# A change to a kernel

A Trainium2 kernel in raw Bass. Each change is traced through the code before it is run; then its result is given, and at the end why.

## The inputs

From the reference program:

~~~python
kernel_name = 'mk_conv_attn_hybrid_d2_conv_nhwc768_r4_8cf580'
~~~

The reference program's inputs, by name, type and shape:

~~~text
x: float32 [4, 16, 16, 192]
L0_conv_in_proj_w: float32 [192, 192]
L0_conv_conv_w: float32 [96, 1, 3, 3]
L0_conv_conv_b: float32 [96]
L0_conv_x_proj_w: float32 [4, 44, 96]
L0_conv_dt_projs_w: float32 [4, 96, 12]
L0_conv_dt_projs_b: float32 [4, 96]
L0_conv_A_logs: float32 [384, 16]
L0_conv_Ds: float32 [384]
L0_conv_out_norm_g: float32 [96]
L0_conv_out_norm_b: float32 [96]
L0_conv_out_proj_w: float32 [192, 96]
L1_attn_w_qkv: float32 [576, 192]
L1_attn_b_qkv: float32 [576]
L1_attn_w_proj: float32 [192, 192]
L1_attn_b_proj: float32 [192]
L1_attn_projection: float32 [64, 16]
L1_ffn_Wq: float32 [192, 192]
L1_ffn_bq: float32 [192]
L1_ffn_Wk: float32 [192, 192]
L1_ffn_bk: float32 [192]
L1_ffn_Wv: float32 [192, 192]
L1_ffn_bv: float32 [192]
L1_ffn_Wr: float32 [192, 12]
L1_ffn_br: float32 [12]
L1_ffn_Wo: float32 [192, 192]
L1_ffn_bo: float32 [192]
L1_ffn_ln_g: float32 [192]
L1_ffn_ln_b: float32 [192]
~~~

## The kernel

This version passes the check below. Parts that the changes do not touch are left out, as marked.

~~~python
from contextlib import ExitStack
import concourse.bass as bass
from concourse import mybir
F32 = mybir.dt.float32
BF16 = mybir.dt.bfloat16
ALU = mybir.AluOpType
ACT = mybir.ActivationFunctionType
AX_X = mybir.AxisListType.X
P = 128
IMAGES, SIDE, CH = 4, 16, 192
L = SIDE * SIDE
IMG = 2
WAYS = 2
TOK = WAYS * L
TILES = IMG * L // P
CK = CH // 2
DI, NS, RANK, DIRS = 96, 16, 12, 4
SN = 8
GRP = P // SN
GROUPS = DI // GRP
PARTS = NS // SN
UNITS = PARTS * GROUPS
PER_IMAGE = DIRS // WAYS
XROWS = RANK + 2 * NS
GN_SIZE = CH // 32
HEADS, HD, FEAT, TOPK = 12, 16, 64, 6
HPC = CK // HD
PAIRS = HEADS // 2
KERNEL_EPS = 0.001
PER_ROUND = TOPK // 2
RING = 4
SLOTS = 6
IN_SLOTS = 4
DECAY_SLOTS = 2
STATE_SLOTS = 4
CHUNK = 32
CHUNKS = DI // CHUNK
PER_CHUNK = CHUNK // GRP
BATCH = CHUNKS
Y_LAG = 4
SOFTPLUS_LINEAR = 40.0
SERIES_BELOW = 0.0025
LAG = 1
PRE_RAW, PRE_CLIP, PRE_EXP, PRE_SERIES, PRE_LN = -4, -3, -2, -1, -1
PRE_MAX, PRE_MAX_SERIES, PRE_INP = 0, 1, 2
FILL_B = (-4, 2)
SECOND_LATER = 3
AT_ROWS, AT_STEP, AT_REPEAT = 0, 3, (7, 13)
LOG_MAX = 82.0
CONST2 = 1 + HPC + TOPK
ONES = 14
BEHIND = (0, 0, 0, 0)
FIRST_STEP = 4
ADD_Y = 3
SCANS = IMAGES * PER_IMAGE
SLOT_COUNT = SCANS * UNITS
FINAL_RING = 8
ATTN_STEPS = (["yT", "yn", "gT", "o", "tn", "tT", "q0", "q1", "q2", "kv00", "kv01", "kv10", "kv11", "cx", "at", "aT",
               "p", "un", "hT", "lg", "cr"])
HEAD_STEPS = ["s0", "t0", "s1", "t1", "w"]
FFN_STEPS = ["wqk", "wv", "fq", "fk", "fv"] + HEAD_STEPS + ["fo", "rn"]
WEIGHT_STEPS = (["w_out", "w_pbd"] + [f"w_qk{i}{rc}{c}" for i in range(2) for rc in range(2) for c in range(2)]
                + ["w_v", "w_proj", "w_f0", "w_f1", "w_f2"])
PE_COST = {"q0": 2.4, "q1": 2.4, "q2": 2.4, "kv00": 2.3, "kv01": 2.3, "kv10": 2.3, "kv11": 2.3, "cx": 3, "at": 3.5, "wqk": 2,
           "wv": 2, "fq": 2.4, "fk": 1.6, "fv": 2, "o": 3, "p": 3, "lg": 4, "s0": 2.5, "s1": 2.5, "t0": 2.5, "t1": 2.5}
PE_COST_ELSE = 1.5
PE_ROOM = 4.0
FRONT_BESIDE = ((0, "conv0", 1), (1, "conv1", 1), (2, "conv2", 1), (3, "z", 0), (4, "silu", 1), (5, "z", 1), (6, "z", 2), (7, "z", 3),
                (9, "conv0", 2), (11, "conv1", 2), (13, "conv2", 2), (15, "silu", 2),
                (17, "conv0", 3), (19, "conv1", 3), (21, "conv2", 3), (23, "silu", 3))
WEIGHTS_AT = (8, 10, 12, 14, 16, 18, 20, 22, 24, 25, 26, 27, 29, 31, 33)
UNITS_AFTER = {step: 1 for step in ("gT", "tT", "q0", "q1", "q2", "kv00", "kv01", "kv10", "kv11", "cx", "aT", "hT", "wqk", "wv", "fq", "fk", "fv", "t0")}
UNITS_AFTER_ELSE = 2
NO_PRODUCT = {"yn", "tn", "un", "rn", "conv0", "conv1", "silu"}
def side_work():
    beside = [[] for _ in range(SLOT_COUNT)]
    for at, step, n in FRONT_BESIDE:
        beside[at].append((step, n))
    for at, step in zip(WEIGHTS_AT, WEIGHT_STEPS):
        beside[at].append((step, 0))
    steps = ATTN_STEPS + FFN_STEPS
    at = {step: i for i, step in enumerate(steps)}
    done = [0] * IMAGES
    def may_go(n):
        if done[n] == len(steps) or n and done[n - 1] < min(len(steps), done[n] + 1 + BEHIND[n]):
            return False
        if n and steps[done[n]] == "s0" and done[n - 1] <= at["w"]:
            return False
        return n < IMG or not (done[n] == at["tT"] and done[n - IMG] <= at["fv"] or done[n] == at["un"] and done[n - IMG] <= at["fo"])
# ... lines 90 to 111 left out
def products(step, n):
    if step in NO_PRODUCT:
        return []
    if step in WEIGHT_STEPS:
        return [step]
    if step == "conv2":
        return [f"conv_{n}"]
    if step in HEAD_STEPS:
        heads = [] if step == "w" else range(int(step[1]), TOPK, 2)
        return {"s": [f"s{n}{j}" for j in heads], "t": [f"pt{n}{j}" for j in heads], "w": [f"pv{n}", f"pd{n}"]}[step[0]]
    return [f"{step}_{n}"]
def preparing(u, at):
    n = (u - at) // UNITS + 1
    if u == max(0, at + SECOND_LATER - (at > PRE_INP)):
        return 1
    return n if (u - at) % UNITS == 0 and 1 < n < SCANS else None
def ring_plan():
    beside, rest = side_work()
    names = ["gm0", "w_in", "gv0", "w_xp", "w_dt", "xh_0", "gm1", "gv1", "w_alog", "w_fold", "xh_1", "xh_2", "xh_3", "d0"]
    for u in range(SLOT_COUNT):
        if preparing(u, PRE_RAW):
            names.append(f"d{preparing(u, PRE_RAW)}")
        for item in beside[u]:
            names += products(*item)
    early = len(names)
    for item in rest:
        names += products(*item)
    plan, held, turn = {}, [0] * FINAL_RING, 0
    for i, name in enumerate(names):
        at = turn % (RING if i < early else FINAL_RING)
        turn = turn + 1 if i + 1 != early else 0
        plan[name] = (i, at, held[at])
        held[at] += 1
    return plan
def hybrid_kernel(nc, x, in_proj_w, conv_w, conv_b, x_proj_w, dt_w, dt_b, A_logs, Ds, norm_g, norm_b, out_proj_w,
# ... lines 147 to 150 left out
    with ExitStack() as ctx:
        ctx.enter_context(nc.allow_non_contiguous_dma(reason="small parameter vectors"))
        def sb(name, shape, dt=F32):
            return ctx.enter_context(nc.sbuf_tensor(name, shape, dt))
        def shared(name, *tenants):
            def words(shape, dt):
                n = 1
                for d in shape[1:]:
                    n *= d
                return n * (2 if dt == BF16 else 4) // 4
# ... lines 161 to 171 left out
                        ap = ap.rearrange(f"p ({' '.join(dims)}) -> p {' '.join(dims)}",
                                          **{d: shape[1 + i] for i, d in enumerate(dims)})
                    views.append(ap)
            return views
        def sem(name):
            return ctx.enter_context(nc.semaphore(name))
        step_rows = nc.dram_tensor("step_rows", [2, DI, 2 * TOK], F32, kind="Internal").ap()
        c_rows = nc.dram_tensor("c_rows", [2, PARTS, SN, TOK], F32, kind="Internal").ap()
        b_bc = [ctx.enter_context(nc.psum_tensor(f"b_bc{i}", [P, TOK], F32)) for i in range(PARTS)]
        drv = ctx.enter_context(nc.psum_tensor("drv", [P, TOK], F32))
        y_acc = ctx.enter_context(nc.psum_tensor("y_acc", [P, TOK], F32))
        banks = [ctx.enter_context(nc.psum_tensor(f"ring{i}", [P, TOK], F32)) for i in range(RING)]
        banks += b_bc + [drv, y_acc]
        def bank(name):
            return banks[ring[name][1]]
# ... lines 187 to 234 left out
        cT = [cT0, sb("cT1", [CK + 1, L])]
        c_rep = sb("c_rep", [P, PARTS, TOK])
        in_rep = sb("in_rep", [P, IN_SLOTS, 2, TOK])
        pre_w = sb("pre_w", [DI, DIRS, DI + NS])
        w_b = sb("w_b", [DI, DIRS, PARTS, P])
        spl = sb("spl", [DI, TOK])
        spe = sb("spe", [DI, TOK])
        sps = sb("sps", [DI, TOK])
        step2 = sb("step2", [DI + NS, 2, TOK])
        sel_m = sb("sel_m", [CK, IMG, 2, TOPK, HD])
        sel_u = sb("sel_u", [CK, IMG, 2, TOPK, HD])
        xs = sb("xs", [DI, IMAGES, WAYS, L])
        ao = sb("ao", [P, TILES, CH])
        res = sb("res", [P, TILES, CH])
        inv_den = sb("inv_den", [CK, L])
# ... lines 250 to 259 left out
        decay = sb("decay", [P, 2, DECAY_SLOTS, WAYS, L])
        state = sb("state", [P, STATE_SLOTS, TOK])
        outp = sb("outp", [P, SLOTS, TOK])
# ... lines 263 to 278 left out
        nmax = sb("nmax", [P, PER_ROUND, 2])
        one_of = sb("one_of", [P, 2, 2, HD])
        gn_banks = [b_bc[0], b_bc[1], drv, y_acc]
        S = {n: sem("s_" + n) for n in (
            "w_in w_op w_xp w_alog w_small w_gb w_qkv w_proj w_ffn w_wo w_bo zeroed const const2 ones ident filled repl small neg_a "
            "gn_turned gn_stats gn_agg gn_dev gn_var gn_eps gn_rsqrt gn_bias xn padded z_kept gate_e gate_s conv conv_e taps minus_cb xs0 xs "
            "a_exp raw c_kept step_kept b_there sp_t sp_s sp_l sp_max sp_in sp_exp sp_ln step decay drive state outp y_mm y_ev y_part "
            "stat_y agg_y eps_y rsqrt_y norm_y gate stat_t agg_t eps_t rsqrt_t neg_t shift_t norm_t query key ctx_lo a_rec att "
            "stat_u agg_u eps_u rsqrt_u neg_u shift_u norm_u router_in prob_max prob weighed logit_eq rank slot_of vals val_rows hot sel "
            "stat_r agg_r eps_r rsqrt_r norm_r wsel_zero fin"
        ).split()}
        S["outd"] = [sem(f"s_outd{b}") for b in range(IMG)]
        S["x"] = [sem(f"s_x{n}") for n in range(IMAGES)]
# ... lines 292 to 295 left out
        def fetched(eng, name):
            eng.wait_ge(S["filled"], ring[name][0] + 1)
        def reuse(eng, name):
            _, at, held = ring[name]
            if held:
                eng.wait_ge(free[at], held)
        def taken(eng, name):
            eng.wait_ge(freed(name), ring[name][2] + 1)
        def freed(name):
            return free[ring[name][1]]
        def round_of(n, j):
            return j // 2, n * TOPK + j % 2 * PER_ROUND + j // 2
        def round_before(n, j):
            return (n, j - 1) if j % 2 else (n - 1, j + 1) if n else None
        def gated(eng, n):
            if n:
                taken(eng, f"conv_{n}")
            else:
                eng.wait_ge(S["xs0"], 1)
        def unit(u):
            n, g = u // UNITS, u % UNITS
            third, q = g % GROUPS % CHUNKS, g % GROUPS // CHUNKS
            return n // PER_IMAGE, n % PER_IMAGE, g // GROUPS, PER_CHUNK * third + q
        block = ctx.enter_context(nc.Block())
        @block.sync
        def _(sp):
# ... lines 322 to 326 left out
            for i in range(PARTS):
                rows = DIRS * GROUPS
                sp.dma_start(alog[i * rows:(i + 1) * rows, :].rearrange("g (c s) -> g c s", s=SN),
                             A_logs.rearrange("(g c) n -> g c n", c=GRP)[:, :, i * SN:(i + 1) * SN]).then_inc(S["w_alog"], 16)
            sp.dma_start(cw[:], conv_w.rearrange("c a y x -> c (a y x)")).then_inc(S["w_small"], 16)
            sp.dma_start(cb[:, 0:1], conv_b.rearrange("(c a) -> c a", a=1)).then_inc(S["w_small"], 16)
# ... lines 333 to 348 left out
            sp.dma_start(wr[CK:CK + 1, 1, :], br.rearrange("(a c) -> a c", a=1)).then_inc(S["w_wo"], 16)
            sp.dma_start(wo[:], Wo.rearrange("(o p) c -> p o c", p=CK)).then_inc(S["w_wo"], 16)
            for i in range(IMG):
                sp.dma_start(wos[i][CK:CK + 1, :], bo.rearrange("(a c) -> a c", a=1)).then_inc(S["w_bo"], 16)
            def keep_c(n):
                taken(sp, f"d{n}")
                sp.dma_start(c_rows[n % 2].rearrange("i s t -> (i s) t"), step2[DI:, 0, :]).then_inc(S["c_kept"], 16)
            def repeat_c(n, i):
                sp.wait_ge(S["c_kept"], 16 * (n + 1))
                if n:
                    sp.wait_ge(S["outp"], UNITS * (n - 1) + GROUPS * (i + 1))
                sp.dma_start(c_rep[:, i, :], c_rows[n % 2, i].unsqueeze(0).to_broadcast([GRP, SN, TOK])).then_inc(S["c_there"][i], 16)
            def keep_step(n):
                sp.wait_ge(S["step"], n + 1)
                if n >= 2:
                    sp.wait_ge(S["decay"], UNITS * (n - 1))
                sp.dma_start(step_rows[n % 2], step2[0:DI, :, :].rearrange("p a t -> p (a t)")).then_inc(S["step_kept"], 16)
            def repeat_step(u):
                _, _, _, g = unit(u)
                n = u // UNITS
                if u % UNITS == 0:
                    sp.wait_ge(S["step_kept"], 16 * (n + 1))
                if u >= IN_SLOTS:
                    sp.wait_ge(S["decay"], u - IN_SLOTS + 1)
                    sp.wait_ge(S["drive"], u - IN_SLOTS + 1)
                rows = step_rows[n % 2, GRP * g:GRP * (g + 1), :]
                sp.dma_start(in_rep[:, u % IN_SLOTS, :, :].rearrange("p a t -> p (a t)"),
                             rows.unsqueeze(1).to_broadcast([GRP, SN, 2 * TOK])).then_inc(S["in_there"][u % IN_SLOTS], 16)
            keep_c(0)
            keep_step(0)
            for u in range(2):
                repeat_step(u)
            for i in range(PARTS):
                repeat_c(0, i)
            for u in range(2, IN_SLOTS):
                repeat_step(u)
            for u in range(SLOT_COUNT):
                n, at = u // UNITS + 1, u % UNITS
                later = SECOND_LATER if n == 1 else 0
                if n < SCANS and at == AT_ROWS + later:
                    keep_c(n)
                if n < SCANS and at == AT_STEP + later:
                    keep_step(n)
                if n < SCANS and at == AT_REPEAT[0]:
                    repeat_c(n, 0)
                if n > 1 and at == AT_REPEAT[1] - UNITS:
                    repeat_c(n - 1, 1)
                if u + IN_SLOTS < SLOT_COUNT:
                    repeat_step(u + IN_SLOTS)
# ... lines 398 to 404 left out
        def _(pool):
# ... lines 406 to 433 left out
            def inv_sqrt(dst, src, ready, count, done):
                pool.wait_ge(S[ready], count)
                g.tensor_tensor(dst, src, neg_half[0:dst.shape[0], 0:dst.shape[1]], ALU.pow).then_inc(S[done], 1)
# ... lines 437 to 449 left out
            def orders(n):
                gated(pool, n)
                g.tensor_copy(xs[:, n, 1, :].rearrange("p (x y) -> p x y", x=SIDE),
                              xs[:, n, 0, :].rearrange("p (y x) -> p x y", x=SIDE)).then_inc(S["xs"], 1)
            def series(n):
                pool.wait_ge(S["sp_exp"], n + 1)
                pool.wait_ge(S["sp_max"], n)
                g.tensor_scalar(sps[:], spe[:], -0.5, 1.0, ALU.mult, ALU.add).then_inc(S["sp_t"], 1)
                pool.wait_ge(S["sp_t"], n + 1)
                g.tensor_tensor(sps[:], sps[:], spe[:], ALU.mult).then_inc(S["sp_s"], 1)
            def pre_inp(n):
                pool.wait_ge(S["sp_max"], n + 1)
                pool.wait_ge(S["xs"], n // PER_IMAGE + 1)
                g.tensor_tensor(step2[0:DI, 1, :], step2[0:DI, 0, :], xs[:, n // PER_IMAGE, :, :].rearrange("p e l -> p (e l)"),
                                ALU.mult).then_inc(S["step"], 1)
            def weigh(u):
                _, _, part, c16 = unit(u)
                if u % GROUPS == 0:
                    pool.wait_ge(S["c_there"][part], 16 * (u // UNITS + 1))
                pool.wait_ge(S["state"], u + 1)
                if u >= SLOTS:
                    pool.wait_ge(S["y_mm"], u - SLOTS + 1)
                g.tensor_tensor(outp[:, u % SLOTS, :], state[:, u % STATE_SLOTS, :], c_rep[:, part, :],
                                ALU.mult).then_inc(S["outp"], 1)
            def side(step, n):
                h, b = n // IMG, n % IMG
# ... lines 476 to 478 left out
                for at, (tag, where, eps) in enumerate((("y", "yT", 1e-5), ("t", "o", 1e-5), ("u", "p", 1e-5), ("r", "fo", 1e-12))):
                    if step == where:
                        pool.wait_ge(S["agg_" + tag], 2 * (n + 1))
                        g.tensor_scalar(mv[:, at, ts, 1], mv[:, at, ts, 1], eps, None, ALU.add).then_inc(S["eps_" + tag], 1)
                        inv_sqrt(rs[:, at, ts], mv[:, at, ts, 1], "eps_" + tag, n + 1, "rsqrt_" + tag)
                        if tag in "tu":
                            g.tensor_scalar(mv[:, at, ts, 0], mv[:, at, ts, 0], -1.0, None, ALU.mult).then_inc(S["neg_" + tag], 1)
                            pool.wait_ge(S["neg_" + tag], n + 1)
                            pool.wait_ge(S["rsqrt_" + tag], n + 1)
                            g.tensor_tensor(mv[:, at, ts, 0], mv[:, at, ts, 0], rs[:, at, ts], ALU.mult).then_inc(S["shift_" + tag], 1)
                if step[0] == "q":
                    i = 2 * int(step[1])
                    taken(pool, f"{step}_{n}")
                    g.tensor_scalar(qp[:, i:i + 2, b * L:(b + 1) * L], qp[:, i:i + 2, b * L:(b + 1) * L], KERNEL_EPS, None, ALU.add).then_inc(S["query"], 1)
                if step[:2] == "kv":
                    t, j, w = 2 * b + int(step[2]), int(step[3]), HPC * FEAT
                    taken(pool, f"{step}_{n}")
                    g.tensor_scalar(kp[:, t, j * w:(j + 1) * w], kp[:, t, j * w:(j + 1) * w], KERNEL_EPS, None, ALU.add).then_inc(S["key"], 1)
                if step == "yn":
                    pool.wait_ge(S["norm_y"], 3 * (n + 1))
                    g.tensor_tensor(yn[:, ts, :], yn[:, ts, :], z[:, n, :, :], ALU.mult).then_inc(S["gate"], 1)
                if step == "rn":
                    pool.wait_ge(S["norm_r"], 4 * (n + 1))
                    g.tensor_tensor(res[:, ts, :], res[:, ts, :], x_tok[:, 2 * n:2 * n + 2, :], ALU.add).then_inc(S["fin"], 1)
            orders(0)
            for u in range(SLOT_COUNT):
# ... lines 505 to 518 left out
        def _(act):
            a = nc.scalar
            def evac(name, *copies):
                fetched(act, name)
                for dst, src in copies:
                    ins = a.copy(dst, src)
                ins.then_inc(freed(name), 1)
# ... lines 526 to 532 left out
            def group_normed(n):
                for c in range(2):
                    s = 2 * n + c
                    a.activation(xnT[:, c, n * L:(n + 1) * L], gn_banks[n][0:CK, c * L:(c + 1) * L],
                                 ACT.Identity, bias=gbi[:, s:s + 1], scale=grs[:, s:s + 1]).then_inc(S["xn"], 1)
            def pad(n):
                act.wait_ge(S["const"], 8)
                evac(f"xh_{n}", (xpad[:, n, 1:SIDE + 1, 1:SIDE + 1],
                                 bank(f"xh_{n}")[0:DI, 0:L].rearrange("p (y x) -> p y x", y=SIDE)))
            def front(step, n):
# ... lines 543 to 553 left out
                if step == "silu":
# ... lines 555 to 560 left out
                    act.wait_ge(S["conv_e"], 3 * n + 2)
                    a.activation(sg[:], sg[:], ACT.Exp, scale=-1.0).then_inc(S["conv_e"], 1)
            act.wait_ge(S["gn_bias"], 1)
            group_normed(0)
# ... lines 565 to 568 left out
            taken(act, "w_alog")
            a.activation(a_neg[:], a_log[:], ACT.Exp).then_inc(S["a_exp"], 1)
            act.wait_ge(S["conv"], 9)
            a.activation(sg[:], acc[:], ACT.Exp, scale=-1.0).then_inc(S["conv_e"], 1)
            act.wait_ge(S["conv_e"], 1)
            a.activation(sg[:], sg[:], ACT.Ln, bias=1.0).then_inc(S["conv_e"], 1)
            act.wait_ge(S["conv_e"], 2)
            a.activation(sg[:], sg[:], ACT.Exp, scale=-1.0).then_inc(S["conv_e"], 1)
            evac("w_fold", (pre_w[:, :, 0:DI], bank("w_fold")[0:DI, 0:DIRS * DI].rearrange("p (k c) -> p k c", k=DIRS)))
            act.wait_ge(S["gn_bias"], 2)
# ... lines 579 to 594 left out
                    evac(step, *[(dsts[c], srcs[0:CK + c, c, :, :]) for c in range(2)])
                elif step[:3] == "w_f":
                    evac(step, (fT[:, int(step[3]), :, 0:CH], bank(step)[0:CK, 0:2 * CH].rearrange("p (o k) -> p o k", o=2)))
            def pre_raw(n):
                fetched(act, f"d{n}")
                if n > 0:
                    act.wait_ge(S["step_kept"], 16 * n)
                    act.wait_ge(S["c_kept"], 16 * n)
                for e in range(WAYS):
                    k = WAYS * (n % PER_IMAGE) + e
                    ins = a.activation(step2[0:DI, 0, e * L:(e + 1) * L], bank(f"d{n}")[0:DI, e * L:(e + 1) * L], ACT.Identity,
                                       bias=dtb[:, k:k + 1])
                ins.then_inc(S["raw"], 1)
                a.copy(step2[DI:, 0, :], bank(f"d{n}")[DI:DI + NS, :]).then_inc(freed(f"d{n}"), 1)
            def pre_softplus(n):
                act.wait_ge(S["sp_in"], n + 1)
                if n > 0:
                    act.wait_ge(S["sp_s"], n)
                a.activation(spe[:], spl[:], ACT.Exp).then_inc(S["sp_exp"], 1)
                act.wait_ge(S["sp_exp"], n + 1)
                a.activation(spl[:], spe[:], ACT.Ln, bias=1.0).then_inc(S["sp_ln"], 1)
            def expo(u):
                _, back, part, c16 = unit(u)
                slot = u % IN_SLOTS
                act.wait_ge(S["in_there"][slot], 16 * (u // IN_SLOTS + 1))
                if u >= DECAY_SLOTS:
                    act.wait_ge(S["state"], u - DECAY_SLOTS + 1)
                kept = slice(0, L - 1) if back else slice(1, L)
                for e in range(WAYS):
                    at = (part * DIRS + WAYS * back + e) * GROUPS + c16
                    ins = a.activation(decay[:, back, u % DECAY_SLOTS, e, kept],
                                       in_rep[:, slot, 0, :].rearrange("p (e l) -> p e l", e=WAYS)[:, e, kept],
                                       ACT.Exp, scale=a_neg[:, at:at + 1])
                ins.then_inc(S["decay"], 1)
            def turned_probs(n, j):
                if n:
                    act.wait_ge(S["weighed"], n)
                name = f"pt{n}{j}"
                evac(name, (probT[:, j % 2, j // 2, :], bank(name)[:, :]))
            def exp_scores(n, j):
                i, count = round_of(n, j)
                name = f"s{n}{j}"
                act.wait_ge(S["prob_max"], count + 1)
                before = round_before(n, j)
                if before:
                    fetched(act, "pt%d%d" % before)
                for q in range(2):
                    a.activation(prob[:, i, q, :], bank(name)[:, q * L:(q + 1) * L], ACT.Exp,
                                 bias=nmax[:, i, q:q + 1]).then_inc(S["prob"] if q == 0 else freed(name), 1)
            def side(step, n):
                h, b = n // IMG, n % IMG
# ... lines 646 to 737 left out
        def _(dve):
# ... lines 739 to 744 left out
            def turned_stats(n, c):
                if c == 0:
                    dve.wait_ge(S["gn_turned"], n + 1)
                v.bn_stats(gst[:, 2 * n + c, :], gn_banks[n][0:CK, c * L:(c + 1) * L]).then_inc(S["gn_stats"], 1)
            def collected(first, last, count):
                dve.wait_ge(S["gn_stats"], count)
                for s in range(2 * first, 2 * last):
                    v.bn_aggr(gmv[:, s, :], gst[:, s, :]).then_inc(S["gn_agg"], 1)
            def group_deviations(i, cols):
                w = cols.stop - cols.start
                fetched(dve, f"gm{i}")
                dve.wait_ge(S["gn_agg"], cols.stop)
                v.tensor_copy(gmean[:, cols], bank(f"gm{i}")[0:CK, 0:w]).then_inc(freed(f"gm{i}"), 1)
                taken(dve, f"gm{i}")
                v.tensor_tensor(gdv[:, cols], gmv[:, cols, 0], gmean[:, cols], ALU.subtract).then_inc(S["gn_dev"], 1)
                dve.wait_ge(S["gn_dev"], 2 * i + 1)
                v.tensor_tensor(gsq[:, cols], gdv[:, cols], gdv[:, cols], ALU.mult).then_inc(S["gn_dev"], 1)
                dve.wait_ge(S["gn_dev"], 2 * i + 2)
                v.tensor_tensor(gva[:, cols], gsq[:, cols], gmv[:, cols, 1], ALU.add).then_inc(S["gn_var"], 1)
            def group_rsqrt(i, cols):
                fetched(dve, f"gv{i}")
                v.tensor_scalar(gve[:, cols], bank(f"gv{i}")[0:CK, 0:cols.stop - cols.start], 1e-5, None, ALU.add).then_inc(freed(f"gv{i}"), 1)
                taken(dve, f"gv{i}")
                v.tensor_scalar(gmean[:, cols], gmean[:, cols], -1.0, None, ALU.mult).then_inc(S["gn_eps"], 1)
            def group_bias(i, cols):
                dve.wait_ge(S["gn_rsqrt"], i + 1)
                v.tensor_tensor(gbi[:, cols], gmean[:, cols], grs[:, cols], ALU.mult).then_inc(S["gn_bias"], 1)
# ... lines 772 to 793 left out
            def front(step, h):
                if step == "silu":
                    dve.wait_ge(S["conv_e"], 3 * (h + 1))
                    fetched(dve, f"conv_{h}")
                    v.scalar_tensor_tensor(xs[:, h, 0, :], bank(f"conv_{h}")[0:DI, 0:L], cb[:, 0:1], sg[:], ALU.add,
                                           ALU.mult).then_inc(freed(f"conv_{h}"), 1)
                if step == "z":
                    dve.wait_ge(S["z_kept"], h + 1)
                    dve.wait_ge(S["gate_e"], 2 * (h + 1))
                    v.tensor_tensor(z[:, h, :, :], z[:, h, :, :], ze[:], ALU.mult).then_inc(S["gate_s"], 1)
            def weights(step):
                if step == "w_out":
                    dve.wait_ge(S["w_qkv"], 48)
                    dve.wait_ge(S["ident"], 1)
                    v.tensor_copy(prep[:], proj[:].unsqueeze(1).to_broadcast([FEAT, HPC, HD])).then_inc(S["repl"], 1)
                    v.tensor_copy(irep[:], ident[0:FEAT, 0:FEAT].unsqueeze(1).to_broadcast([FEAT, HPC, FEAT])).then_inc(S["repl"], 1)
                if step == "w_pbd":
                    fetched(dve, "w_pbd")
                    dve.wait_ge(S["const"], 8)
                    v.scalar_tensor_tensor(pbd[:], bank("w_pbd")[0:CK, 0:HPC * FEAT], float(HD) ** -0.25,
                                           pmask[:].rearrange("p a b -> p (a b)"), ALU.mult, ALU.mult).then_inc(freed("w_pbd"), 1)
            v.tensor_scalar(cb[:, 1:2], cb[:, 0:1], -1.0, None, ALU.mult).then_inc(S["minus_cb"], 1)
            taken(dve, "xh_0")
            sums = acc[:].rearrange("p (y x) -> p y x", y=SIDE)
            for i in range(9):
                window = xpad[:, 0, i // 3:i // 3 + SIDE, i % 3:i % 3 + SIDE]
                if i == 0:
                    v.tensor_scalar(sums, window, cw[:, 0:1], cb[:, 0:1], ALU.mult, ALU.add).then_inc(S["conv"], 1)
                else:
                    dve.wait_ge(S["conv"], i)
                    v.scalar_tensor_tensor(sums, window, cw[:, i:i + 1], sums, ALU.mult, ALU.add).then_inc(S["conv"], 1)
            fetched(dve, "w_alog")
            v.tensor_scalar(a_log[:], bank("w_alog")[:, 0:DIRS * UNITS], LOG_MAX, None, ALU.min).then_inc(freed("w_alog"), 1)
            group_rsqrt(1, others)
            dve.wait_ge(S["conv_e"], 3)
            v.tensor_tensor(xs[:, 0, 0, :], acc[:], sg[:], ALU.mult).then_inc(S["xs0"], 1)
            group_bias(1, others)
            dve.wait_ge(S["a_exp"], 1)
            v.tensor_scalar(a_neg[:], a_neg[:], -1.0, None, ALU.mult).then_inc(S["neg_a"], 1)
            for i in range(IMG):
                v.memset(cT[i][CK:CK + 1, :], 1.0).then_inc(S["ones"], 1)
            v.reduce_sum(dsum[:], dsk[:], AX_X).then_inc(S["small"], 1)
            def pre_clip(n):
                dve.wait_ge(S["raw"], n + 1)
                v.tensor_scalar(spl[:], step2[0:DI, 0, :], SOFTPLUS_LINEAR, None, ALU.min).then_inc(S["sp_in"], 1)
            def pre_ln(n):
                dve.wait_ge(S["sp_ln"], n + 1)
                v.scalar_tensor_tensor(spl[:], spe[:], SERIES_BELOW, spl[:], ALU.is_ge, ALU.mult).then_inc(S["sp_l"], 1)
            def pre_max(n):
                dve.wait_ge(S["sp_l"], 2 * n + 1)
                v.tensor_tensor(step2[0:DI, 0, :], step2[0:DI, 0, :], spl[:], ALU.max).then_inc(S["sp_l"], 1)
            def pre_max_series(n):
                dve.wait_ge(S["sp_l"], 2 * n + 2)
                dve.wait_ge(S["sp_s"], n + 1)
                v.tensor_tensor(step2[0:DI, 0, :], step2[0:DI, 0, :], sps[:], ALU.max).then_inc(S["sp_max"], 1)
            def drive_of(u):
                _, _, part, c16 = unit(u)
                slot = u % IN_SLOTS
                if u % GROUPS == 0:
                    dve.wait_ge(S["b_there"], PARTS * (u // UNITS) + part + 1)
                dve.wait_ge(S["in_there"][slot], 16 * (u // IN_SLOTS + 1))
                if u:
                    dve.wait_ge(S["state"], u)
                v.tensor_tensor(drv[:, :], in_rep[:, slot, 1, :], b_bc[part][:, :], ALU.mult).then_inc(S["drive"], 1)
            def scan(u):
                dve.wait_ge(S["drive"], u + 1)
                dve.wait_ge(S["decay"], u + 1)
                if u >= STATE_SLOTS:
                    dve.wait_ge(S["outp"], u - STATE_SLOTS + 1)
                back = unit(u)[1]
                order = slice(None, None, -1) if back else slice(None)
                held = decay[:, back, u % DECAY_SLOTS, :, :].rearrange("p e l -> p (e l)")
                v.tensor_tensor_scan(state[:, u % STATE_SLOTS, :][:, order], held[:, order], drv[:, :][:, order],
                                     0.0, ALU.mult, ALU.add).then_inc(S["state"], 1)
            def add_y(n):
                b = n % IMG
                dve.wait_ge(S["y_mm"], PER_IMAGE * UNITS * (n + 1))
                if n == 0:
                    dve.wait_ge(S["small"], 1)
                if n >= IMG:
                    fetched(dve, f"yT_{n - IMG}")
                v.scalar_tensor_tensor(y_sum[:, b, :], xs[:, n, 0, :], dsum[:, 0:1], y_acc[0:DI, 0:L],
                                       ALU.mult, ALU.add).then_inc(S["y_part"], 1)
                dve.wait_ge(S["y_part"], n + 1)
                turned = y_sum[:, b, :].rearrange("p (y x) -> p x y", x=SIDE)
                v.tensor_tensor(turned, turned, y_acc[0:DI, L:2 * L].rearrange("p (x y) -> p x y", x=SIDE),
                                ALU.add).then_inc(S["y_ev"], 1)
            def statistics(n, i, src_of, tag):
                b = n % IMG
                for t in range(2):
                    v.bn_stats(mst[:, i, 2 * b + t, :], src_of(t)).then_inc(S["stat_" + tag], 1)
                dve.wait_ge(S["stat_" + tag], 2 * (n + 1))
                for t in range(2):
                    v.bn_aggr(mv[:, i, 2 * b + t, :], mst[:, i, 2 * b + t, :]).then_inc(S["agg_" + tag], 1)
            def normed_affine(n, i, dst, src_of, tag, gain, bias, product=None):
                b = n % IMG
                dve.wait_ge(S["rsqrt_" + tag], n + 1)
                dve.wait_ge(S["w_gb"], 64)
                each = 3 if product else 4
                for t in range(2):
                    v.scalar_tensor_tensor(dst[:, 2 * b + t, :], src_of(t), mv[:, i, 2 * b + t, 0:1], gain, ALU.subtract,
                                           ALU.mult).then_inc(freed(product) if product and t == 1 else S["norm_" + tag], 1)
                dve.wait_ge(S["norm_" + tag], each * n + each - 2)
                if product:
                    taken(dve, product)
                for t in range(2):
                    v.scalar_tensor_tensor(dst[:, 2 * b + t, :], dst[:, 2 * b + t, :], rs[:, i, 2 * b + t:2 * b + t + 1], bias,
                                           ALU.mult, ALU.add).then_inc(S["norm_" + tag], 1)
            def residual(dst, src, name):
                fetched(dve, name)
                v.tensor_tensor(dst, src, bank(name)[:, 0:2 * CH].rearrange("p (t c) -> p t c", t=2), ALU.add).then_inc(freed(name), 1)
                taken(dve, name)
# ... lines 906 to 934 left out
            def row_max(n, j):
                i, count = round_of(n, j)
                name = f"s{n}{j}"
                fetched(dve, name)
                before = round_before(n, j)
                if before:
                    taken(dve, "s%d%d" % before)
                v.tensor_reduce(nmax[:, i, :], bank(name)[:, :].rearrange("p (q k) -> p q k", q=2), AX_X, ALU.max,
                                negate=True).then_inc(S["prob_max"], 1)
            def keep_heads(n):
                p = n % IMG
                dve.wait_ge(S["weighed"], n + 1)
                v.reciprocal(inv_den[:], bank(f"pd{n}")[0:CK, 0:L]).then_inc(freed(f"pd{n}"), 1)
                taken(dve, f"pd{n}")
                v.tensor_tensor(cT[p][0:CK, :], bank(f"pv{n}")[0:CK, 0:L], inv_den[:], ALU.mult).then_inc(freed(f"pv{n}"), 1)
            def side(step, n):
# ... lines 951 to 968 left out
                elif step == "at":
# ... lines 970 to 973 left out
                    for t in range(2):
                        v.tensor_tensor(ao[:, 2 * b + t, :].rearrange("p (h d) -> p h d", d=HD), src[:, t, :, 0:HD],
                                        arec[:, 2 * b + t, :].unsqueeze(2).to_broadcast([P, HEADS, HD]),
                                        ALU.mult).then_inc(S["att"] if t == 0 else freed(name), 1)
                elif step == "p":
                    residual(tk, tk, name)
# ... lines 980 to 982 left out
                elif step == "cr":
                    fetched(dve, name)
                    if n >= IMG:
                        dve.wait_ge(S["hot"], 4 * (n - 1))
                    v.tensor_copy(col[:, :, :, b], bank(name)[0:CK, 0:6].rearrange("p (u i) -> p u i", u=3)).then_inc(freed(name), 1)
                    taken(dve, f"cr_{n}")
                    if n >= IMG:
# ... lines 990 to 1010 left out
                    residual(res[:, ts, :], hn[:, ts, :], name)
                    statistics(n, 3, lambda t: res[:, 2 * b + t, :], "r")
                elif step == "rn":
                    normed_affine(n, 3, res, lambda t: res[:, 2 * b + t, :], "r", gb[:, 1, :], gb[:, 2, :])
            pre_clip(0)
            dve.wait_ge(S["sp_exp"], 1)
            v.tensor_scalar(sps[:], spe[:], -0.5, 1.0, ALU.mult, ALU.add).then_inc(S["sp_t"], 1)
            dve.wait_ge(S["sp_t"], 1)
            v.tensor_tensor(sps[:], sps[:], spe[:], ALU.mult).then_inc(S["sp_s"], 1)
            pre_ln(0)
            pre_max(0)
            pre_max_series(0)
            dve.wait_ge(S["sp_max"], 1)
            dve.wait_ge(S["xs"], 1)
            v.tensor_tensor(step2[0:DI, 1, :], step2[0:DI, 0, :], xs[:, 0, :, :].rearrange("p e l -> p (e l)"), ALU.mult).then_inc(S["step"], 1)
            for u in range(SLOT_COUNT):
                if u % (PER_IMAGE * UNITS) == ADD_Y and u > UNITS:
                    add_y(u // (PER_IMAGE * UNITS) - 1)
                drive_of(u)
                scan(u)
                for at, part in ((PRE_CLIP, pre_clip), (PRE_LN, pre_ln), (PRE_MAX, pre_max), (PRE_MAX_SERIES, pre_max_series)):
# ... lines 1032 to 1044 left out
            def begin(name):
                reuse(pe, name)
                return bank(name)
            def done(ins):
                ins.then_inc(S["filled"], 1)
            pe.wait_ge(S["ident"], 1)
            def turn_input(n):
                pe.wait_ge(S["x"][n], 16)
                for c in range(2):
                    for t in range(2):
                        ins = t_.transpose(gn_banks[n][0:CK, c * L + t * P:c * L + (t + 1) * P],
                                           x_tok[:, 2 * n + t, c * CK:(c + 1) * CK], idn)
                ins.then_inc(S["gn_turned"], 1)
            def group_means(i, cols):
                b_ = begin(f"gm{i}")
                pe.wait_ge(S["const"], 8)
                pe.wait_ge(S["gn_agg"], cols.stop)
                done(t_.matmul(b_[0:CK, 0:cols.stop - cols.start], avg6[:], gmv[:, cols, 0], start=True, stop=True))
            def group_vars(i, cols):
                b_ = begin(f"gv{i}")
                pe.wait_ge(S["gn_var"], i + 1)
                done(t_.matmul(b_[0:CK, 0:cols.stop - cols.start], avg6[:], gva[:, cols], start=True, stop=True))
            def inner(n):
                b_ = begin(f"xh_{n}")
                pe.wait_ge(S["xn"], 2 * (n + 1))
                for c in range(2):
                    ins = t_.matmul(b_[0:DI, 0:L], inT[:, c, 0:DI], xnT[:, c, n * L:(n + 1) * L], start=(c == 0), stop=(c == 1))
                done(ins)
# ... lines 1073 to 1106 left out
            def front(step, n):
                b_ = begin(f"{step}_{n}")
                pe.wait_ge(S["xn"], 2 * (n + 1))
                for t in range(2):
                    for c in range(2):
                        at = n * L + t * P
                        ins = t_.matmul(b_[:, t * DI:(t + 1) * DI], xnT[:, c, at:at + P], inT[:, c, DI:2 * DI],
                                        start=(c == 0), stop=(c == 1))
                done(ins)
# ... lines 1116 to 1145 left out
            def way(b_, n, e):
                i, k = n // PER_IMAGE, WAYS * (n % PER_IMAGE) + e
                if e:
                    pe.wait_ge(S["xs"], i + 1)
                else:
                    gated(pe, i)
                return t_.matmul(b_[0:DI + NS, e * L:(e + 1) * L], pre_w[:, k, :], xs[:, i, e, :], start=True, stop=True)
            def pre(n):
                b_ = begin(f"d{n}")
                for e in range(WAYS):
                    ins = way(b_, n, e)
                done(ins)
            def fill_b(n, part):
                if n:
                    pe.wait_ge(S["drive"], UNITS * (n - 1) + GROUPS * (part + 1))
                i = n // PER_IMAGE
                pe.wait_ge(S["xs"], i + 1)
                for e in range(WAYS):
                    k = WAYS * (n % PER_IMAGE) + e
                    ins = t_.matmul(b_bc[part][:, e * L:(e + 1) * L], w_b[:, k, part, :], xs[:, i, e, :], start=True, stop=True)
                ins.then_inc(S["b_there"], 1)
            def sum_states(first):
                g = first % (PER_IMAGE * UNITS)
                n = first // (PER_IMAGE * UNITS)
                pe.wait_ge(S["outp"], first + BATCH)
                if g == 0 and n > 0:
                    pe.wait_ge(S["y_ev"], n)
                for u in range(first, first + BATCH):
                    c16 = unit(u)[3]
                    rows = slice(CHUNK * (c16 // PER_CHUNK), CHUNK * (c16 // PER_CHUNK + 1))
                    at = CHUNK - GRP - GRP * (c16 % PER_CHUNK)
                    t_.matmul(y_acc[rows, :], band[:, at:at + CHUNK], outp[:, u % SLOTS, :],
                              start=(g == 0), stop=(g == PER_IMAGE * UNITS - BATCH)).then_inc(S["y_mm"], 1)
            def scores(n, r):
                p = n % IMG
                heads = range(r, TOPK, 2)
                banks_ = [begin(f"s{n}{j}") for j in heads]
                for q in range(2):
                    for j, b_ in zip(heads, banks_):
                        rows = slice(2 * HD * (j // 2), 2 * HD * (j // 2 + 1))
                        ins = t_.matmul(b_[:, q * L:(q + 1) * L], fq[p][rows, r, q * P:(q + 1) * P], fk[p][rows, :],
                                        start=True, stop=True)
                        if q == 1:
                            done(ins)
            def turn_probs(n, r):
                p = n % IMG
                for j in range(r, TOPK, 2):
                    b_ = begin(f"pt{n}{j}")
                    taken(pe, f"s{n}{j}")
                    for kt in range(2):
                        for q in range(2):
                            ins = t_.transpose(b_[:, (2 * kt + q) * P:(2 * kt + q + 1) * P],
                                               prob[:, j // 2, q, kt * P:(kt + 1) * P], idn)
                    done(ins)
# ... lines 1200 to 1216 left out
            def turn(b_, src, b):
                for c in range(2):
                    for t in range(2):
                        ins = t_.transpose(b_[0:CK, c * L + t * P:c * L + (t + 1) * P], src[:, 2 * b + t, c * CK:(c + 1) * CK], idn)
                done(ins)
# ... lines 1222 to 1399 left out
_INS = ["x"] + ["L0_conv_" + n for n in ("in_proj_w", "conv_w", "conv_b", "x_proj_w", "dt_projs_w", "dt_projs_b", "A_logs",
# ... lines 1401 to 1403 left out
_OUTS = [((4, 16, 16, 192), "float32")]
def kernel(**inputs):
# ... lines 1406 to 1411 left out
    for name in _INS:
        a = _np.ascontiguousarray(inputs[name])
        arrays[f"in_{name}_dram"] = a
        args.append(nc.dram_tensor(f"in_{name}_dram", a.shape, _mybir.dt.from_np(a.dtype), kind="ExternalInput").ap())
    for i, (shape, dtype) in enumerate(_OUTS):
        dt = _mybir.dt.from_np(_np.dtype(dtype))
        args.append(nc.dram_tensor(f"out_{i}_dram", shape, dt, kind="ExternalOutput").ap())
# ... lines 1419 to 1423 left out
~~~

## The check

Each version is built for the chip and then run in the instruction-level simulator with its race detector on. The run must end, and the outputs must be finite and agree with the reference within bounds. A version can fail by a data race, a semaphore race, a deadlock, NaN or inf, wrong values, a read of memory that it has not written, or a refusal by the build. The simulator fills memory that was never written with NaN and refuses most reads of bytes that still belong to an earlier tile. The race detector takes semaphore waits and drains, with what follows from them, as order. Queue order serves between TensorE's matmuls and transposes, except in the row-tile case below; on another engine it does not order a compute instruction's write after an earlier compute instruction's read, whatever the distance. It also counts as data races, when nothing orders them, two engines on one PSUM bank and 32-partition quadrant, reads included; two matmuls from different row tiles of one tiling mode into one bank and quadrant; and two Pool instructions in which different Q7 cores both read or both write the same 16 partitions, the cores being counted from each operand's start partition. A wait on an engine's compute instruction covers its earlier compute instructions. Most reads of SBUF or PSUM bytes last written under another tensor's name are refused, padding included.

## Change 1, to the kernel above

~~~diff
--- before.py
+++ after.py
@@ -41,11 +41,11 @@
 SOFTPLUS_LINEAR = 40.0
 SERIES_BELOW = 0.0025
 LAG = 1
-PRE_RAW, PRE_CLIP, PRE_EXP, PRE_SERIES, PRE_LN = -4, -3, -2, -1, -1
-PRE_MAX, PRE_MAX_SERIES, PRE_INP = 0, 1, 2
+PRE_RAW, PRE_CLIP, PRE_EXP, PRE_SERIES, PRE_LN = 0, 1, 2, 3, 3
+PRE_MAX, PRE_MAX_SERIES, PRE_INP = 4, 5, 6
 FILL_B = (-4, 2)
-SECOND_LATER = 3
-AT_ROWS, AT_STEP, AT_REPEAT = 0, 3, (7, 13)
+SECOND_EARLIER = 1
+AT_ROWS, AT_REPEAT = 3, (7, 13)
 LOG_MAX = 82.0
 CONST2 = 1 + HPC + TOPK
 ONES = 14
@@ -122,7 +122,7 @@
     return [f"{step}_{n}"]
 def preparing(u, at):
     n = (u - at) // UNITS + 1
-    if u == max(0, at + SECOND_LATER - (at > PRE_INP)):
+    if u == max(0, at - SECOND_EARLIER - (at > PRE_INP)):
         return 1
     return n if (u - at) % UNITS == 0 and 1 < n < SCANS else None
 def ring_plan():
@@ -175,7 +175,6 @@
             return views
         def sem(name):
             return ctx.enter_context(nc.semaphore(name))
-        step_rows = nc.dram_tensor("step_rows", [2, DI, 2 * TOK], F32, kind="Internal").ap()
         c_rows = nc.dram_tensor("c_rows", [2, PARTS, SN, TOK], F32, kind="Internal").ap()
         b_bc = [ctx.enter_context(nc.psum_tensor(f"b_bc{i}", [P, TOK], F32)) for i in range(PARTS)]
         drv = ctx.enter_context(nc.psum_tensor("drv", [P, TOK], F32))
@@ -238,9 +237,8 @@
         pre_w = sb("pre_w", [DI, DIRS, DI + NS])
         w_b = sb("w_b", [DI, DIRS, PARTS, P])
         spl = sb("spl", [DI, TOK])
-        spe = sb("spe", [DI, TOK])
         sps = sb("sps", [DI, TOK])
-        step2 = sb("step2", [DI + NS, 2, TOK])
+        step2 = sb("step2", [DI + NS, 2, 2, TOK])
         sel_m = sb("sel_m", [CK, IMG, 2, TOPK, HD])
         sel_u = sb("sel_u", [CK, IMG, 2, TOPK, HD])
         xs = sb("xs", [DI, IMAGES, WAYS, L])
@@ -282,7 +280,7 @@
         S = {n: sem("s_" + n) for n in (
             "w_in w_op w_xp w_alog w_small w_gb w_qkv w_proj w_ffn w_wo w_bo zeroed const const2 ones ident filled repl small neg_a "
             "gn_turned gn_stats gn_agg gn_dev gn_var gn_eps gn_rsqrt gn_bias xn padded z_kept gate_e gate_s conv conv_e taps minus_cb xs0 xs "
-            "a_exp raw c_kept step_kept b_there sp_t sp_s sp_l sp_max sp_in sp_exp sp_ln step decay drive state outp y_mm y_ev y_part "
+            "a_exp raw c_kept b_there sp_t sp_s sp_l sp_max sp_in sp_exp sp_ln step decay drive state outp y_mm y_ev y_part "
             "stat_y agg_y eps_y rsqrt_y norm_y gate stat_t agg_t eps_t rsqrt_t neg_t shift_t norm_t query key ctx_lo a_rec att "
             "stat_u agg_u eps_u rsqrt_u neg_u shift_u norm_u router_in prob_max prob weighed logit_eq rank slot_of vals val_rows hot sel "
             "stat_r agg_r eps_r rsqrt_r norm_r wsel_zero fin"
@@ -352,30 +350,24 @@
                 sp.dma_start(wos[i][CK:CK + 1, :], bo.rearrange("(a c) -> a c", a=1)).then_inc(S["w_bo"], 16)
             def keep_c(n):
                 taken(sp, f"d{n}")
-                sp.dma_start(c_rows[n % 2].rearrange("i s t -> (i s) t"), step2[DI:, 0, :]).then_inc(S["c_kept"], 16)
+                sp.dma_start(c_rows[n % 2].rearrange("i s t -> (i s) t"), step2[DI:, n % 2, 0, :]).then_inc(S["c_kept"], 16)
             def repeat_c(n, i):
                 sp.wait_ge(S["c_kept"], 16 * (n + 1))
                 if n:
                     sp.wait_ge(S["outp"], UNITS * (n - 1) + GROUPS * (i + 1))
                 sp.dma_start(c_rep[:, i, :], c_rows[n % 2, i].unsqueeze(0).to_broadcast([GRP, SN, TOK])).then_inc(S["c_there"][i], 16)
-            def keep_step(n):
-                sp.wait_ge(S["step"], n + 1)
-                if n >= 2:
-                    sp.wait_ge(S["decay"], UNITS * (n - 1))
-                sp.dma_start(step_rows[n % 2], step2[0:DI, :, :].rearrange("p a t -> p (a t)")).then_inc(S["step_kept"], 16)
             def repeat_step(u):
                 _, _, _, g = unit(u)
                 n = u // UNITS
                 if u % UNITS == 0:
-                    sp.wait_ge(S["step_kept"], 16 * (n + 1))
+                    sp.wait_ge(S["step"], n + 1)
                 if u >= IN_SLOTS:
                     sp.wait_ge(S["decay"], u - IN_SLOTS + 1)
                     sp.wait_ge(S["drive"], u - IN_SLOTS + 1)
-                rows = step_rows[n % 2, GRP * g:GRP * (g + 1), :]
+                rows = step2[GRP * g:GRP * (g + 1), n % 2, :, :].rearrange("p a t -> p (a t)")
                 sp.dma_start(in_rep[:, u % IN_SLOTS, :, :].rearrange("p a t -> p (a t)"),
                              rows.unsqueeze(1).to_broadcast([GRP, SN, 2 * TOK])).then_inc(S["in_there"][u % IN_SLOTS], 16)
             keep_c(0)
-            keep_step(0)
             for u in range(2):
                 repeat_step(u)
             for i in range(PARTS):
@@ -384,11 +376,8 @@
                 repeat_step(u)
             for u in range(SLOT_COUNT):
                 n, at = u // UNITS + 1, u % UNITS
-                later = SECOND_LATER if n == 1 else 0
-                if n < SCANS and at == AT_ROWS + later:
+                if n < SCANS and at == AT_ROWS:
                     keep_c(n)
-                if n < SCANS and at == AT_STEP + later:
-                    keep_step(n)
                 if n < SCANS and at == AT_REPEAT[0]:
                     repeat_c(n, 0)
                 if n > 1 and at == AT_REPEAT[1] - UNITS:
@@ -454,13 +443,14 @@
             def series(n):
                 pool.wait_ge(S["sp_exp"], n + 1)
                 pool.wait_ge(S["sp_max"], n)
-                g.tensor_scalar(sps[:], spe[:], -0.5, 1.0, ALU.mult, ALU.add).then_inc(S["sp_t"], 1)
+                spe = step2[0:DI, n % 2, 1, :]
+                g.tensor_scalar(sps[:], spe, -0.5, 1.0, ALU.mult, ALU.add).then_inc(S["sp_t"], 1)
                 pool.wait_ge(S["sp_t"], n + 1)
-                g.tensor_tensor(sps[:], sps[:], spe[:], ALU.mult).then_inc(S["sp_s"], 1)
+                g.tensor_tensor(sps[:], sps[:], spe, ALU.mult).then_inc(S["sp_s"], 1)
             def pre_inp(n):
                 pool.wait_ge(S["sp_max"], n + 1)
                 pool.wait_ge(S["xs"], n // PER_IMAGE + 1)
-                g.tensor_tensor(step2[0:DI, 1, :], step2[0:DI, 0, :], xs[:, n // PER_IMAGE, :, :].rearrange("p e l -> p (e l)"),
+                g.tensor_tensor(step2[0:DI, n % 2, 1, :], step2[0:DI, n % 2, 0, :], xs[:, n // PER_IMAGE, :, :].rearrange("p e l -> p (e l)"),
                                 ALU.mult).then_inc(S["step"], 1)
             def weigh(u):
                 _, _, part, c16 = unit(u)
@@ -598,21 +588,20 @@
             def pre_raw(n):
                 fetched(act, f"d{n}")
                 if n > 0:
-                    act.wait_ge(S["step_kept"], 16 * n)
                     act.wait_ge(S["c_kept"], 16 * n)
                 for e in range(WAYS):
                     k = WAYS * (n % PER_IMAGE) + e
-                    ins = a.activation(step2[0:DI, 0, e * L:(e + 1) * L], bank(f"d{n}")[0:DI, e * L:(e + 1) * L], ACT.Identity,
+                    ins = a.activation(step2[0:DI, n % 2, 0, e * L:(e + 1) * L], bank(f"d{n}")[0:DI, e * L:(e + 1) * L], ACT.Identity,
                                        bias=dtb[:, k:k + 1])
                 ins.then_inc(S["raw"], 1)
-                a.copy(step2[DI:, 0, :], bank(f"d{n}")[DI:DI + NS, :]).then_inc(freed(f"d{n}"), 1)
+                a.copy(step2[DI:, n % 2, 0, :], bank(f"d{n}")[DI:DI + NS, :]).then_inc(freed(f"d{n}"), 1)
             def pre_softplus(n):
                 act.wait_ge(S["sp_in"], n + 1)
                 if n > 0:
                     act.wait_ge(S["sp_s"], n)
-                a.activation(spe[:], spl[:], ACT.Exp).then_inc(S["sp_exp"], 1)
+                a.activation(step2[0:DI, n % 2, 1, :], spl[:], ACT.Exp).then_inc(S["sp_exp"], 1)
                 act.wait_ge(S["sp_exp"], n + 1)
-                a.activation(spl[:], spe[:], ACT.Ln, bias=1.0).then_inc(S["sp_ln"], 1)
+                a.activation(spl[:], step2[0:DI, n % 2, 1, :], ACT.Ln, bias=1.0).then_inc(S["sp_ln"], 1)
             def expo(u):
                 _, back, part, c16 = unit(u)
                 slot = u % IN_SLOTS
@@ -835,17 +824,17 @@
             v.reduce_sum(dsum[:], dsk[:], AX_X).then_inc(S["small"], 1)
             def pre_clip(n):
                 dve.wait_ge(S["raw"], n + 1)
-                v.tensor_scalar(spl[:], step2[0:DI, 0, :], SOFTPLUS_LINEAR, None, ALU.min).then_inc(S["sp_in"], 1)
+                v.tensor_scalar(spl[:], step2[0:DI, n % 2, 0, :], SOFTPLUS_LINEAR, None, ALU.min).then_inc(S["sp_in"], 1)
             def pre_ln(n):
                 dve.wait_ge(S["sp_ln"], n + 1)
-                v.scalar_tensor_tensor(spl[:], spe[:], SERIES_BELOW, spl[:], ALU.is_ge, ALU.mult).then_inc(S["sp_l"], 1)
+                v.scalar_tensor_tensor(spl[:], step2[0:DI, n % 2, 1, :], SERIES_BELOW, spl[:], ALU.is_ge, ALU.mult).then_inc(S["sp_l"], 1)
             def pre_max(n):
                 dve.wait_ge(S["sp_l"], 2 * n + 1)
-                v.tensor_tensor(step2[0:DI, 0, :], step2[0:DI, 0, :], spl[:], ALU.max).then_inc(S["sp_l"], 1)
+                v.tensor_tensor(step2[0:DI, n % 2, 0, :], step2[0:DI, n % 2, 0, :], spl[:], ALU.max).then_inc(S["sp_l"], 1)
             def pre_max_series(n):
                 dve.wait_ge(S["sp_l"], 2 * n + 2)
                 dve.wait_ge(S["sp_s"], n + 1)
-                v.tensor_tensor(step2[0:DI, 0, :], step2[0:DI, 0, :], sps[:], ALU.max).then_inc(S["sp_max"], 1)
+                v.tensor_tensor(step2[0:DI, n % 2, 0, :], step2[0:DI, n % 2, 0, :], sps[:], ALU.max).then_inc(S["sp_max"], 1)
             def drive_of(u):
                 _, _, part, c16 = unit(u)
                 slot = u % IN_SLOTS
@@ -1014,15 +1003,15 @@
                     normed_affine(n, 3, res, lambda t: res[:, 2 * b + t, :], "r", gb[:, 1, :], gb[:, 2, :])
             pre_clip(0)
             dve.wait_ge(S["sp_exp"], 1)
-            v.tensor_scalar(sps[:], spe[:], -0.5, 1.0, ALU.mult, ALU.add).then_inc(S["sp_t"], 1)
+            v.tensor_scalar(sps[:], step2[0:DI, 0, 1, :], -0.5, 1.0, ALU.mult, ALU.add).then_inc(S["sp_t"], 1)
             dve.wait_ge(S["sp_t"], 1)
-            v.tensor_tensor(sps[:], sps[:], spe[:], ALU.mult).then_inc(S["sp_s"], 1)
+            v.tensor_tensor(sps[:], sps[:], step2[0:DI, 0, 1, :], ALU.mult).then_inc(S["sp_s"], 1)
             pre_ln(0)
             pre_max(0)
             pre_max_series(0)
             dve.wait_ge(S["sp_max"], 1)
             dve.wait_ge(S["xs"], 1)
-            v.tensor_tensor(step2[0:DI, 1, :], step2[0:DI, 0, :], xs[:, 0, :, :].rearrange("p e l -> p (e l)"), ALU.mult).then_inc(S["step"], 1)
+            v.tensor_tensor(step2[0:DI, 0, 1, :], step2[0:DI, 0, 0, :], xs[:, 0, :, :].rearrange("p e l -> p (e l)"), ALU.mult).then_inc(S["step"], 1)
             for u in range(SLOT_COUNT):
                 if u % (PER_IMAGE * UNITS) == ADD_Y and u > UNITS:
                     add_y(u // (PER_IMAGE * UNITS) - 1)
~~~

### Trace

1. Hunks in order.
- Constants: the `PRE_*` offsets move from -4..2 to 0..6. `SECOND_EARLIER` replaces `SECOND_LATER`, `AT_ROWS` becomes 3, and `AT_STEP` goes.
- `preparing`: first-case formula for scan 1. `ring_plan` reads it for the `d{n}` positions.
- `step_rows` (DRAM), semaphore `step_kept`, `keep_step` and `spe` are removed.
- `step2` becomes [112, 2, 2, 512], indexed by `n % 2`, then plane 0 (step) or 1 (input).
- SP: `keep_c` reads `step2[DI:, n % 2, 0, :]`. `repeat_step` waits on `step` and copies straight from `step2`.
- Pool: `series` and `pre_inp` use plane 1 as `spe`, then as the input.
- ACT: `pre_raw` drops its `step_kept` wait. `pre_softplus` writes Exp into plane 1.
- DVE: `pre_clip`, `pre_ln`, `pre_max`, `pre_max_series` and the scan 0 lines are re-indexed.

2. Schedule numbers. GROUPS = 96/16 = 6, UNITS = 12, SCANS = 8, SLOT_COUNT = 96. For scan 1 the old slots are RAW max(0,-1)=0, CLIP 0, EXP 1, SERIES and LN 2, MAX 3, MAX_SERIES 4, INP 5. The new ones are RAW max(0,-1)=0, CLIP 0, EXP 1, SERIES and LN 2, MAX 3, MAX_SERIES 4, INP 6-1-0=5. They are identical. Scan 2 moves from units 8..14 to 12..18, and scan 7 is prepared in units 72..78. For `at` = 6 and u = 0, n = -6//12+1 = 0, which is rejected. No scan is skipped or doubled.

3. Does scan 2 come too late? Unit 24 is fetched by SP in iteration 20 and waits `step` 3. That increment comes from `pre_inp(2)` at Pool unit 18. Units up to 23 are fetched by iteration 19, so Pool, ACT and DVE reach unit 18 without unit 24. For scan 7, unit 84 is fetched in iteration 80 and its step is made at unit 78. No cycle appears.

4. `FILL_B` is unchanged, but its caller is left out. Used directly as `preparing(u, -4)`, scan 2 would fall at unit 8 and wait `drive` 12+6 = 18 there, ahead of the PE sums, which the passing kernel could hardly survive. An offset of UNITS + `FILL_B`, 8 and 14, would suit the `at > PRE_INP` term. It would move scan 1's fills from 10 and 16 to 6 and 12. The fill at 6 waits `drive` 6, which needs state 5, hence `outp` 1 and no `y_mm`. The fill at 12 waits `drive` 12, then state 11, `outp` 7 and `y_mm` 1, supplied by `sum_states(0)`, which should be long issued. Under that reading both are met, but the call itself is unseen.

5. Removed wait: `act.wait_ge(S["step_kept"], 16 * n)`. Can `pre_raw(n)` overwrite rows that a DMA still reads? It writes buffer `n % 2`, last holding scan n-2, whose readers are the fetches of units 12(n-2)..12(n-1)-1. For n = 2 these are units 0..11, and ACT writes at unit 13, its offset being `PRE_RAW` + `LAG`. By then `expo(8)`..`expo(11)` have each run `act.wait_ge(S["in_there"][slot], 16 * (u // IN_SLOTS + 1))`: slots 0..3 at 48. Each slot has one DMA in flight, since reissue waits `decay` of the prior use. The Trainium skill's DMA page says the full count means the data has landed, so all reads are over. For n = 7, units 60..71 are covered by `expo(71)` before unit 72. Closed. Scans 0 and 1 write fresh buffers.

6. Did that wait also protect `spl`? `pre_clip(n)` writes `spl`, which `pre_max(n-1)` reads on the same engine, and queue order does not serve there. `pre_max_series(n-1)` executed `dve.wait_ge(S["sp_l"], 2 * n + 2)` with its own n, which covers `pre_max(n-1)`. ACT's read in Exp and write in Ln of n-1 are covered by DVE's `sp_ln` wait in `pre_ln`. Closed by those two waits.

7. Plane 1 holds two values in turn. Exp writes it, and the readers are Ln (`sp_ln`), `pre_ln` (`sp_l`) and both Pool `series` operations (`sp_s`). `pre_inp(n)` waits `sp_max` n+1, raised by `pre_max_series`, which waited `sp_l` 2n+2 and `sp_s` n+1, while `pre_ln` waited `sp_ln`. Every reader precedes the overwrite. For scan 0 the DVE reads feed `sps`; `pre_max_series(0)` waits `sp_s` 1, and `sp_max` 1 is awaited before the multiply. Exp of scan n over the input of n-2 is ordered as in step 5.

8. Plane 0: clip reads it, then `pre_max` writes it after `sp_l` 2n+1, whose wait covers the earlier DVE clip. `pre_inp` reads it after `sp_max`. The fetch of unit 12n waits `step` n+1, so both planes are complete, and later units follow that wait on SP. The writers of both planes use the name `step2`, rows 0:96, and each fetch reads 16*g..16*g+15 with g at most 5. Nothing unwritten is read.

9. C rows. `keep_c(n)` waits `taken(d{n})`, whose increment sits on the copy into `step2[DI:, n % 2, 0, :]`. It is issued at SP iteration 3, 15, 27 and so on, while ACT frees `d{n}` at 0, 13, 25. `pre_raw(2)` waits `c_kept` 32, from `keep_c(1)` in iteration 3. The write of `c_rows[0]` by `keep_c(2)` at 15 must follow `repeat_c(0, 1)`. `repeat_c(1, 1)` at 13 waits `outp` 12, and unit 6 already waited `c_there[1]`. For n = 3 at 27, `repeat_c(2, 1)` at 25 waits `outp` 24, past unit 18's wait. `repeat_c(2, 0)` at 19 comes after `keep_c(2)`. Ordered.

10. New DMA source: `rows.unsqueeze(1).to_broadcast([GRP, SN, 2 * TOK])` from SBUF gives dims of 16 partitions, step 0 count 8, and 1024 contiguous words. The later dims do not step partitions, and the skill's DMA page allows a repeating source. The destination is 128 partitions by 1024. The element count 16*8*1024 = 131072 matches. Order: partition 8c+s gets row c, as before. Issue is on SP with F32 on both sides, so no cast. `in_rep` reuse keeps its `decay` and `drive` waits, and the DVE and ACT readers still wait `in_there`.

11. Operand legality: ACT writes SBUF planes from partitions 0 and 96, and Pool touches only SBUF, starting at partition 0 throughout. Space: `step2` goes from 4096 to 8192 bytes per partition and `spe` frees 2048, net +2048. The total cannot be formed.

12. Ring order: `d2` moves from unit 8 to unit 12, before that unit's side products. PE and ACT presumably take it through `preparing`, but those loops are left out. `held` counts come from the same plan. The former occupant of a four-deep ring at unit 12 belongs to the units just before and is due for consumption within `LAG`. `add_y(0)` at DVE unit 27 needs `y_mm` 24. `pre(3)` at PE unit 24 needs a bank freed and `xs`, neither dependent on DVE unit 27 in the printed lines.

13. Weighing: the riskiest new access is the overwrite of `step2[.., n % 2, ..]` by `pre_raw(n)` against direct SBUF fetches. `expo`'s `in_there` waits through unit 12(n-1)-1 close it. Remaining doubt lies in 2 KiB of space, the SBUF broadcast source, and the unseen fill and ring loops. No printed line yields a fault, so the forecast is a pass.

Verdict before the run: it passes the check (chance of passing: 82 in 100).

### Result

The version passed the check. It also gave the right result on a Trainium2 chip.

## Why change 1 passed

A near version failed with a data race:

~~~text
RaceCondition: Single-core race (core 0)
WRITE(step2) without proper synchronization with prior op READ(step2) that updates s_in_there2 to 48, but this WRITE only waited on s_in_there2 >= 32. The prior op is SDMA packets on HWDGE queue of SP (qSPDynamicHW) engines 0,1,2,3,4,5,6,7,8,9,10,11,12,13,14,15 (#48 on engine 0).
Prior Instruction I-119 :  SP DMACopy wait:S[s_drive]>=7 out=[dt.float32@in_rep_set+2048:[[4096, 128], [1, 1], [1, 1024]]] in=[dt.float32@step2_set+98304:[[2048, 16], [0, 8], [1, 1024]]] queue=qSPDynamicHW mode=Copy oob_is_err=True cce_op=AluOpType.bypass single_packet=False ant_dge_precooked=False  update:S[s_in_there2]+=16
[cut]
~~~

From that version to this one:

~~~diff
--- before.py
+++ after.py
@@ -42,9 +42,9 @@
 SERIES_BELOW = 0.0025
 LAG = 1
-PRE_RAW, PRE_CLIP, PRE_EXP, PRE_SERIES, PRE_LN = -4, -3, -2, -1, -1
-PRE_MAX, PRE_MAX_SERIES, PRE_INP = 0, 1, 2
+PRE_RAW, PRE_CLIP, PRE_EXP, PRE_SERIES, PRE_LN = 0, 1, 2, 3, 3
+PRE_MAX, PRE_MAX_SERIES, PRE_INP = 4, 5, 6
 FILL_B = (-4, 2)
-SECOND_LATER = 3
-AT_ROWS, AT_REPEAT = 0, (7, 13)
+SECOND_EARLIER = 1
+AT_ROWS, AT_REPEAT = 3, (7, 13)
 LOG_MAX = 82.0
 CONST2 = 1 + HPC + TOPK
@@ -123,5 +123,5 @@
 def preparing(u, at):
     n = (u - at) // UNITS + 1
-    if u == max(0, at + SECOND_LATER - (at > PRE_INP)):
+    if u == max(0, at - SECOND_EARLIER - (at > PRE_INP)):
         return 1
     return n if (u - at) % UNITS == 0 and 1 < n < SCANS else None
@@ -377,6 +377,5 @@
             for u in range(SLOT_COUNT):
                 n, at = u // UNITS + 1, u % UNITS
-                later = SECOND_LATER if n == 1 else 0
-                if n < SCANS and at == AT_ROWS + later:
+                if n < SCANS and at == AT_ROWS:
                     keep_c(n)
                 if n < SCANS and at == AT_REPEAT[0]:
~~~

The riskiest place is `pre_raw(n)` on ACT. It overwrites `step2[.., n % 2, ..]`, which `repeat_step` now reads by DMA, and `act.wait_ge(S["step_kept"], 16 * n)` is gone. For scan 2 the readers are the fetches of units 0 to 11. With `PRE_RAW` = 0 and `LAG` = 1, `preparing(u, PRE_RAW + LAG)` gives scan 2 unit 13 on ACT. By then `expo(8)` to `expo(11)` have run `act.wait_ge(S["in_there"][slot], 16 * (u // IN_SLOTS + 1))`, which is 48 on all four slots, so every read has finished.

The near version had `PRE_RAW` = -4, which with `LAG` = 1 puts scan 2 at unit 9 on ACT. The prior DMA waits `s_drive` >= 7, so it is the fetch of unit 10. Its slot is 2, and its source 98304 = 48 * 2048 is row 48, buffer 0, g = 3. It raises `s_in_there2` to 48. ACT's last wait on that slot was for unit 6, which is 32, exactly as the message says. The message does not name the write; it is likely the activation in `pre_raw(2)`.

The deciding rule is in the check and the message: a compute instruction's write needs a wait that covers the earlier read by an SP DMA. The Trainium skill's DMA page adds that only the full count means a DMA has landed. ACT's unit loop is left out, but the message's 32 fits it.

The trace in hindsight. The forecast was right. Step 5 decided it: it names the readers (units 0 to 11), the write at unit 13 and the waits at 48, the same pair that the near version's message shows uncovered.

Step 4 guessed how `FILL_B` is called, step 12 guessed at the ring and `LAG`, and step 5's "By then" assumes the left-out ACT loop runs `expo` in unit order. The pass settles, for the simulator, the 2 KiB of growth, the SBUF source with a step of 0, and the fill and ring order. The separate chip run gave the right result; it does not itself prove the ordering.

To carry over. When a staging copy is removed and DMAs read a two-way buffer directly, list the last fetches from each half. Check that the next writer's engine has already waited for the full semaphore count of every slot at the unit where the schedule constants place that write.
